# A change to a kernel

A Trainium2 kernel in raw Bass. Each change is traced through the code before it is run; then its result is given, and at the end why.

## The inputs

From the reference program:

~~~python
kernel_name = 'mk_adj_preln_d2_adj_r2_3a23d5'
_drawn_inputs = setup_inputs
def setup_inputs(seed: int=0):
    np.random.seed(seed)
    _w = jnp.asarray
    def _rec_inputs():
        import jax
        import jax.numpy as jnp
        _gk = jax.random.key(seed)
        x = -0.000929 + 1 * jax.random.normal(jax.random.fold_in(_gk, 1), (4096, 128), jnp.float32)
        _a = jax.random.bernoulli(jax.random.fold_in(_gk, 2), 0.00390625, (4096, 4096))
        _a = jnp.logical_or(_a, jnp.eye(4096, dtype=bool))
        _af = _a.astype(jnp.float32)
        adj = _af
        return (x, adj)
    x, adj = _rec_inputs()
    def _L0_gnn_setup():
        import jax, jax.numpy as jnp
        import numpy as np
        N, DIN, DOUT = (4096, 128, 128)
        NEG = -9000000000000000.0
        ALPHA = 0.2
        key = jax.random.key(seed)
        kx, ka, kw, ks, kr = jax.random.split(key, 5)
        X = jax.random.normal(kx, (N, DIN), dtype=jnp.float32)
        A = (jax.random.uniform(ka, (N, N)) < 0.01).astype(jnp.float32)
        A = A.at[jnp.arange(N), jnp.arange(N)].set(1.0)
        lim_w = float(np.sqrt(6.0 / (DIN + DOUT)))
        W = jax.random.uniform(kw, (DOUT, DIN), jnp.float32, -lim_w, lim_w)
        b = jnp.zeros((DOUT,), jnp.float32)
        lim_a = float(np.sqrt(6.0 / (DOUT + 1)))
        a_s = jax.random.uniform(ks, (DOUT, 1), jnp.float32, -lim_a, lim_a)
        a_r = jax.random.uniform(kr, (DOUT, 1), jnp.float32, -lim_a, lim_a)
        return {'X': X, 'A': A, 'W': W, 'b': b, 'a_s': a_s, 'a_r': a_r}
    _L0_gnn_all = _L0_gnn_setup()
    _L0_gnn_in = {k: v for k, v in _L0_gnn_all.items() if k in ('W', 'b', 'a_s', 'a_r')}
    del _L0_gnn_all
    def _L1_gnn_setup():
        import jax, jax.numpy as jnp
        import numpy as np
        N, D = (4096, 128)
        EDGE_PROB = 0.005
        COS_EPS = 1e-08
        key = jax.random.key(seed)
        kx, ka = jax.random.split(key)
        x = jax.random.normal(kx, (N, D), dtype=jnp.float32)
        adj = (jax.random.uniform(ka, (N, N)) < EDGE_PROB).astype(jnp.float32)
        return {'t': jnp.float32(0.0), 'x': x, 'adj': adj, 'alpha': jnp.float32(0.5), 'beta': jnp.float32(1.0)}
    _L1_gnn_all = _L1_gnn_setup()
    _L1_gnn_in = {k: v for k, v in _L1_gnn_all.items() if k in ('t', 'alpha', 'beta')}
    del _L1_gnn_all
    return {'x': x, 'adj': adj, 'L0_gnn_W': _L0_gnn_in['W'], 'L0_gnn_b': _L0_gnn_in['b'], 'L0_gnn_a_s': _L0_gnn_in['a_s'], 'L0_gnn_a_r': _L0_gnn_in['a_r'], 'L1_gnn_t': _L1_gnn_in['t'], 'L1_gnn_alpha': _L1_gnn_in['alpha'], 'L1_gnn_beta': _L1_gnn_in['beta']}
def setup_inputs(seed=0):
    import zlib
    import numpy as np
    out = dict(_drawn_inputs(seed))
    spreads = {'L0_gnn_b': (0.0, 0.1)}
    factors = {}
    for name, (base, spread) in spreads.items():
        noise = np.random.default_rng([zlib.crc32(name.encode()), seed]).standard_normal(out[name].shape)
        drawn = base * np.exp(spread * noise) if base else spread * noise
        out[name] = jnp.asarray(drawn.astype(out[name].dtype))
    for name, factor in factors.items():
        out[name] = (out[name] * factor).astype(out[name].dtype)
    return out
~~~

## The kernel

This version passes the check below. Parts that the changes do not touch are left out, as marked.

~~~python
from contextlib import ExitStack
import concourse.bass as bass
from concourse import mybir
ALU = mybir.AluOpType
ACT = mybir.ActivationFunctionType
F32 = mybir.dt.float32
F16 = mybir.dt.float16
BF16 = mybir.dt.bfloat16
U8 = mybir.dt.uint8
U16 = mybir.dt.uint16
AX = mybir.AxisListType
P = 128
SLOPE = 0.2
LN_EPS = 1e-5
COS_EPS = 1e-8
HN_SCALE = 256.0
DH_SCALE = 1024.0
H_SCALE = 64.0
EDGE = 4.0
Y_SCALE = 16.0
def gat_then_cosine_diffusion(nc, x, adjT, WT, params, out):
    N, D = x.shape
    T = N // P
    CW = 1024
    C = N // CW
    R = CW // P
    HW = CW // 2
    RH = R // 2
    A = D + 1
    BK = 3
    NT = C * T
    SLOTS = 4
    ASLOTS = 4
    TP = T // 2
    assert D == P and N == C * CW
    assert T * EDGE < 256
    def bank(r):
        return r // BK, (r % BK) * A
    BANKS = [(k, min(BK, R - BK * k)) for k in range((R + BK - 1) // BK)]
    def wait(engine, semaphore, value):
        if not (isinstance(value, int) and value <= 0):
            engine.wait_ge(semaphore, value)
    with ExitStack() as ctx:
        def sb(name, shape, dt=F32):
            return ctx.enter_context(nc.sbuf_tensor(name, shape, dt))
        def sem(name):
            return ctx.enter_context(nc.semaphore(name))
        adj8 = sb("adj8", [P, NT, CW], U8)
# ... lines 49 to 52 left out
        wt = sb("wt", [P, 2, CW])
# ... lines 54 to 64 left out
        dis = sb("dis", [P, T])
# ... lines 66 to 69 left out
        disd = sb("disd", [P, T])
# ... lines 71 to 76 left out
        def col(k):
            return sc[:, k:k + 1]
        def row(ap, t):
            return ap[:, bass.ds(t, 1), :].squeeze(1)
        def flat(ap):
            return ap.rearrange("p a b -> p (a b)")
        SHIFT = 16
# ... lines 84 to 96 left out
        wtr = wk[:, 4 * P + 8:4 * P + 8 + A]
        ws_sb = wk[:, 6 * P:7 * P]
        adj_pairs = flat(adj8[:, :, :]).bitcast(U16).rearrange("p (n i) -> p n i", i=HW)
        dh = flat(stage[:, :, :]).bitcast(F16).rearrange("p (t k d) -> p t k d", k=2, d=D)
        yp = flat(stage[:, 0:2, :]).bitcast(F16).rearrange("p (b k i) -> p b k i", b=2, k=2)
        fin = flat(stage[:, 2:4, :])[:, 0:R * A].rearrange("p (r a) -> p r a", a=A)
        hnT = flat(gbuf[:, :, :])[:, 0:N].bitcast(F16).rearrange("p (k i) -> p k i", k=2)
        hn = flat(degs[:, :, :]).bitcast(F32).rearrange("p (t d) -> p t d", d=D)
        tot = degb[:, :].bitcast(F32)[:, 0:A]
        a16 = flat(wt[:, :, :]).bitcast(BF16).rearrange("p (s i) -> p s i", s=2 * ASLOTS)
        hparts = wt[:, 1, :].bitcast(F16).rearrange("p (k t d) -> p k t d", k=2, d=D)
        ps = ctx.enter_context(nc.psum_tensor("ps", [P, 8, 512], F32))
        def area(k):
            return flat(ps[:, 2 * k:2 * k + 2, :])
        def first_bank(c):
            return 4 * (c % 2)
        def acc(fb, r, width):
            b, o = bank(r)
            return ps[:, fb + b, o:o + width]
        def accs(fb, k, n):
            return ps[:, fb + k, 0:n * A].rearrange("p (r a) -> p r a", a=A)
        THIRD_UNTIL = 14
        def buffers(n):
            return 3 if n < (C - 1) * T + THIRD_UNTIL else 2
        def weights(n):
            b = n % buffers(n)
            return wt3 if b == 2 else wt[:, b, :]
# ... lines 124 to 129 left out
        pow_done = sem("pow_done")
# ... lines 131 to 151 left out
        p_used = sem("p_used")
        count_step = sem("count_step")
        degb_ready = sem("degb_ready")
        deg_psum = sem("deg_psum")
        acc_free = sem("acc_free")
        h1_ready = sem("h1_ready")
        ssq_ready = sem("ssq_ready")
        dh_hi = sem("dh_hi")
        dh_lo = sem("dh_lo")
        a16_dve = sem("a16_dve")
        a16_act = sem("a16_act")
        a16_used = sem("a16_used")
        d_free = [sem(f"d_free{k}") for k in range(2)]
        d_step = sem("d_step")
        hn_ready = sem("hn_ready")
        hnT_psum = sem("hnT_psum")
        hnT_hi = sem("hnT_hi")
        hnT_lo = sem("hnT_lo")
        hp_hi = sem("hp_hi")
        hp_ready = sem("hp_ready")
        tot_psum = sem("tot_psum")
# ... lines 173 to 182 left out
        xt = x.rearrange("(t p) d -> p t d", p=P)
        ot = out.rearrange("(t p) d -> p t d", p=P)
        at = adjT.rearrange("(t p) (c i) -> c t p i", p=P, i=CW)
        POW_LN0 = [q + 1 for q in range(C)]
        def POW_DIS(c):
            return C + 2 * c + 1
        def POW_LN1(c):
            return C + 2 * c + 2
        POW_NORM = (3 * C + 1, 3 * C + 2)
        FIRST_GROUPS = [(hf, 2 * q + g) for q in range(T // (2 * ASLOTS)) for hf in range(2) for g in range(2)]
        FIRST_DONE = [ASLOTS * (1 + max(k for k, (h, _) in enumerate(FIRST_GROUPS) if h == hf)) for hf in range(2)]
        def last(c):
            return isinstance(c, int) and c == C - 1
        def a16_slot(c, hf, g, s, place):
            if place is None:
                return s, (2 * c + hf) * T + g * ASLOTS + s - (ASLOTS - 1)
            return (place % 2) * ASLOTS + s, (place - 2) * ASLOTS + s + 1
        H_BANK = (4, 4, 0, 4)
        G_PARTS = [(0, 2), (2, R)] + [(q * R, (q + 1) * R) for q in range(1, C)]
        block = ctx.enter_context(nc.Block())
        @block.sync
        def _(sp):
            sp.dma_start(par_sb, params).then_inc(w_loaded, 16)
            sp.dma_start(wtr[:, 0:D], WT).then_inc(w_loaded, 16)
            for q in range(C):
                sp.dma_start(res[:, q * R:(q + 1) * R, :], xt[:, q * R:(q + 1) * R, :]).then_inc(x_loaded[q], 16)
            def load(c, g, first):
                for s in range(SLOTS):
                    if not first:
                        sp.wait_ge(adj_kept, c * T + g * SLOTS + s - (SLOTS - 1))
                    sp.dma_start(stage[:, s, :], at[c, g * SLOTS + s]).then_inc(stage_loaded[s], 16)
# ... lines 214 to 225 left out
        def _(pool):
# ... lines 227 to 240 left out
            for k, (dst, src, w) in enumerate(asks):
                pool.wait_ge(pow_asked, k + 1)
                nc.gpsimd.tensor_tensor(dst[:, w], pow_in[:, src, w], half[:, w], ALU.pow).then_inc(pow_done, 1)
        @block.scalar
        def _(act):
            def normalize(dst, t):
                return nc.scalar.activation(dst, res[:, t, :], ACT.Relu, bias=nmr[:, t:t + 1], scale=rstd[:, t:t + 1])
            act.wait_ge(wprod_ready, 1)
            nc.scalar.activation(wtr[:, D:A], ps[:, 7, 128:129], ACT.Copy).then_inc(wprod_kept, 1)
            nc.scalar.activation(brow[:, D:A], ps[:, 7, 130:131], ACT.Copy).then_inc(wprod_kept, 1)
            nc.scalar.activation(col(C_BAS), ps[:, 7, 131:132], ACT.Copy).then_inc(wprod_kept, 1)
            nc.scalar.activation(ws_sb, ps[:, 7, 0:P], ACT.Copy).then_inc(wprod_kept, 1)
            nc.scalar.activation(col(C_EMA), alpha, ACT.Exp, scale=-1.0).then_inc(scal_ready, 1)
            def keep(g, slots=range(SLOTS)):
                for s in slots:
                    act.wait_ge(stage_loaded[s], 16 * g + 16)
                    nc.scalar.activation(adj8[:, g * SLOTS + s, :], stage[:, s, :], ACT.Copy,
                                         scale=EDGE).then_inc(adj_kept, 1)
            def norm0(q):
                act.wait_ge(nmr_ready, q + 1)
                for t in range(q * R, (q + 1) * R):
                    ins = normalize(h0[:, t, :], t)
                ins.then_inc(h0_ready[q], 1)
            def keep_h0T(q):
                act.wait_ge(h0T_psum, q + 1)
                nc.scalar.activation(h0T[:, q * CW:(q + 1) * CW], area(q % 2), ACT.Copy).then_inc(h0T_ready, 1)
            norm0(0)
            keep(0, (0,))
# ... lines 269 to 277 left out
            def c_exp(q):
                act.wait_ge(s_psum, q + 1)
                nc.scalar.activation(cb[:, q * CW:(q + 1) * CW], area(0 if q == 0 else 2), ACT.Exp, bias=col(C_MBS),
                                     scale=-(1 - SLOPE)).then_inc(c_raw, 1)
            GC = T // SLOTS
# ... lines 283 to 287 left out
            for q in range(1, C):
                with act.Fori(3 * q - 1, 3 * q + 2) as g:
                    keep(g)
                c_exp(q)
            def norm1(c, rows=range(R)):
                act.wait_ge(nmr_ready, 3 + c)
                for r in rows:
                    ins = normalize(h1[:, c * R + r, :], c * R + r)
                if R - 1 in rows:
                    ins.then_inc(h1_ready, 1)
            AHEAD = 5
            with act.Fori(3 * C - 1, GC + AHEAD) as g:
                keep(g)
            act.wait_ge(g_ready, len(G_PARTS))
            for c in range(C - 1):
                norm1(c)
                with act.Fori((c + 1) * GC + AHEAD, min((c + 2) * GC + AHEAD, C * GC - 1)) as g:
                    keep(g)
            act.wait_ge(p_used, (C - 1) * T + THIRD_UNTIL)
            keep(C * GC - 1)
            def dis_h(q, rows=range(R)):
                act.wait_ge(pow_done, POW_DIS(q))
                for r in rows:
                    t = q * R + r
                    ins = nc.scalar.activation(dh[:, t, 0, :], h1[:, t, :], ACT.Copy, scale=dis[:, t:t + 1])
                if R - 1 in rows:
                    ins.then_inc(dh_hi, 1)
            def squares(q):
                act.wait_ge(h1_ready, q + 1)
                if q >= 1:
                    act.wait_ge(ssq_ready, q)
                squared = area(1 if q < C - 1 else 2)
                for t in range(R):
                    ins = nc.scalar.activation(squared[:, t * D:(t + 1) * D], h1[:, q * R + t, :], ACT.Square,
                                               accum_out=ssq[:, q * R + t:q * R + t + 1])
                ins.then_inc(ssq_ready, 1)
            act.wait_ge(adj_kept, NT)
            for q in range(C - 1):
                dis_h(q)
            act.wait_ge(acc_free, C - 1)
            for q in range(C - 1):
                squares(q)
            def widen(c, hf, g, place=None):
                for s in range(ASLOTS // 2, ASLOTS):
                    slot, used = a16_slot(c, hf, g, s, place)
                    wait(act, a16_used, used)
                    nc.scalar.activation(a16[:, slot, :], adj8[:, c * T + g * ASLOTS + s, hf * HW:(hf + 1) * HW],
                                         ACT.Copy).then_inc(a16_act, 1)
            def make_hn(c, hf):
                for t in range(RH):
                    tile = c * R + hf * RH + t
                    ins = nc.scalar.activation(hn[:, t, :], row(h1, tile), ACT.Copy, scale=invn[:, bass.ds(tile, 1)])
                ins.then_inc(hn_ready, 1)
            def hnT_high(sub, hf):
                act.wait_ge(hnT_psum, sub)
                w = bass.ds((sub - 1) * HW, HW)
                nc.scalar.activation(hnT[:, 0, w], ps[:, 4 + hf, :], ACT.Copy).then_inc(hnT_hi, 1)
            def high_hp(c):
                nc.scalar.activation(hparts[:, 0, :, :], h1[:, bass.ds(c * R, R), :], ACT.Copy,
                                     scale=H_SCALE).then_inc(hp_hi, 1)
            def beside_diffusion(c, hf):
                widen(c, hf, 0)
                hnT_high(2 * c + hf, 1 - hf)
                for g in range(1, GC):
                    widen(c, hf, g)
                    if g == 3:
                        make_hn(c, hf)
                    if g == 4 and hf == 0:
                        high_hp(c - 1)
                    if g == 4 and hf == 1 and last(c):
                        high_hp(c)
            for place, (hf, g) in enumerate(FIRST_GROUPS):
                if place < 2:
                    act.wait_ge(p_used, NT - 1 + place)
                if place == 6:
                    norm1(C - 1, range(R // 2))
                if place == 7:
                    norm1(C - 1, range(R // 2, R))
                if place == 8:
                    act.wait_ge(h1_ready, C)
                    dis_h(C - 1, range(R // 2))
                if place == 9:
                    dis_h(C - 1, range(R // 2, R))
                if place == 10:
                    squares(C - 1)
                if place == 11:
                    act.wait_ge(pow_done, POW_NORM[0])
                    act.wait_ge(degb_ready, C)
                    make_hn(0, 0)
                widen(0, hf, g, place)
            hnT_high(1, 0)
            make_hn(0, 1)
            act.wait_ge(pow_done, POW_NORM[1])
            with act.Fori(1, C - 1) as c:
                beside_diffusion(c, 0)
                beside_diffusion(c, 1)
            beside_diffusion(C - 1, 0)
            beside_diffusion(C - 1, 1)
            hnT_high(2 * C, 1)
            def expo(n, par):
                act.wait_ge(z_ready, n + 1)
                nc.scalar.activation(area(par), area(par), ACT.Exp, bias=col(C_NB),
                                     scale=col(C_BSC)).then_inc(q_ready, 1)
            def y_high(n, par):
                act.wait_ge(y_ready, n + 1)
                wait(act, y_used, n - 1)
                nc.scalar.activation(yp[:, par, 0, :], wt[:, par, :], ACT.Copy,
                                     scale=Y_SCALE).then_inc(yhi_ready, 1)
            act.wait_ge(a16_used, 2 * NT)
            expo(0, 0)
            expo(1, 1)
            y_high(0, 0)
            expo(2, 0)
            y_high(1, 1)
            def keep_sums(c):
                wait(act, out_ready, c)
                for k, n in BANKS:
                    if k < len(BANKS) - 1:
                        act.wait_ge(sums_ready, c * (len(BANKS) - 1) + k + 1)
                    else:
                        act.wait_ge(y_used, (c + 1) * T)
                    nc.scalar.activation(fin[:, k * BK:k * BK + n, :], accs(4, k, n), ACT.Copy).then_inc(sums_kept, 1)
            for c in range(C):
                if c >= 1:
# ... lines 412 to 425 left out
        def _(pe):
# ... lines 427 to 431 left out
            def keep_clock(n):
                for _ in range(n):
                    pe.matmul(ps[:, 3, 0:P], ones16[:, :], ones16[:, :], start=True, stop=True)
            def turn_h0(q):
                pe.wait_ge(h0_ready[q], 1)
                if q >= 2:
                    pe.wait_ge(h0T_ready, q - 1)
                for t in range(R):
                    mm = pe.transpose(area(q % 2)[:, t * P:(t + 1) * P], h0[:, q * R + t, :], ident[:, :])
                mm.then_inc(h0T_psum, 1)
            def project(q):
                pe.wait_ge(h0T_ready, q + 1)
                if q == 0:
                    pe.wait_ge(wprod_kept, 4)
                if q == 2:
                    pe.wait_ge(h0T_ready, C)
                elif q >= 1:
                    pe.wait_ge(H_kept, (q + 1) // 2)
                for t in range(R):
                    mm = pe.matmul(acc(H_BANK[q], t, A), h0T[:, (q * R + t) * P:(q * R + t + 1) * P], wtr,
                                   start=True, stop=True)
                mm.then_inc(H_psum, 1)
            def scores(q, parts=range(CW // 512)):
                for f in parts:
                    mm = pe.matmul(ps[:, (0 if q == 0 else 4) + f, :], ws_sb,
                                   h0T[:, q * CW + f * 512:q * CW + (f + 1) * 512], start=True, stop=True)
                if CW // 512 - 1 in parts:
                    mm.then_inc(s_psum, 1)
            keep_clock(110)
            turn_h0(0)
# ... lines 462 to 477 left out
            def attend(c, k, k0=0):
                fb = first_bank(c)
                for t in (2 * k, 2 * k + 1):
                    n = c * T + t
                    pe.wait_ge(p_ready, 2 * k0 + n + 1)
                    for r in range(R):
                        mm = pe.matmul(acc(fb, r, A), weights(n)[:, r * P:(r + 1) * P], row(gbuf, 2 * k0 + t),
                                       start=t == 0 and isinstance(k0, int) and r % BK == 0, stop=False,
                                       skip_group_check=True)
                    mm.then_inc(p_used, 1)
            def attend_three(c, k, k0=0):
                for m in range(k, k + 3):
                    attend(c, m, k0)
            def degrees(c):
                pe.wait_ge(degb_ready, c + 1)
                for r in range(R):
                    mm = pe.matmul(ps[:, first_bank(c) + 3, r:r + 1], degb[:, r * P:(r + 1) * P], onesb[:, 0:1],
                                   start=r == 0, stop=r == R - 1, skip_group_check=True)
                mm.then_inc(deg_psum, 1)
            for c in range(C):
                if c == 0:
# ... lines 499 to 511 left out
                else:
                    if c == 1:
                        pe.wait_ge(c_raw, C)
                    else:
                        pe.wait_ge(acc_free, c - 1)
                    for k in range(4):
                        attend(c, k)
                        if k == 1:
                            degrees(c - 1)
                    done = 4
                    if c == C - 1:
                        attend_three(c, done)
                        done = THIRD_UNTIL // 2
                with pe.Fori(0, (TP - done) // 3) as kk:
                    attend_three(c, done, 3 * kk)
            degrees(C - 1)
            def diffuse(c, hf, t, place=None):
                s = t % ASLOTS
                if place is None:
                    slot, before = s, (2 * c + hf) * (T // 2) + (t - s) // 2
                else:
                    slot, before = (place % 2) * ASLOTS + s, place * (ASLOTS // 2)
                pe.wait_ge(a16_dve if s < ASLOTS // 2 else a16_act, before + s % (ASLOTS // 2) + 1)
                if t % R == 0:
                    pe.wait_ge(dh_lo, t // R + 1)
                for r in range(RH):
                    mm = pe.matmul(ps[:, 2 * hf + r // 2, (r % 2) * 2 * D:(r % 2 + 1) * 2 * D],
                                   a16[:, slot, r * P:(r + 1) * P], dh[:, t, :, :].rearrange("p k d -> p (k d)"),
                                   start=t == 0 and r % 2 == 0, stop=t == T - 1, skip_group_check=True)
                mm.then_inc(a16_used, 1)
            def turn_hn(c, hf):
                pe.wait_ge(hn_ready, 2 * c + hf + 1)
                for t in range(RH):
                    mm = pe.transpose(ps[:, 4 + hf, t * P:(t + 1) * P], hn[:, t, :], ident[:, :])
                mm.then_inc(hnT_psum, 1)
            def diffuse_half(c, hf):
                pe.wait_ge(d_free[hf], c)
                for t in range(T - ASLOTS):
                    diffuse(c, hf, t)
                turn_hn(c, hf)
                for t in range(T - ASLOTS, T):
                    diffuse(c, hf, t)
            pe.wait_ge(acc_free, C - 1)
            pe.wait_ge(ssq_ready, C - 1)
            for k, (hf, g) in enumerate(FIRST_GROUPS):
                for s in range(ASLOTS):
                    diffuse(0, hf, g * ASLOTS + s, k)
                if g == T // ASLOTS - 1:
                    turn_hn(0, hf)
            with pe.Fori(1, C) as c:
                diffuse_half(c, 0)
                diffuse_half(c, 1)
            def cosine(c, t, n, par):
                wait(pe, y_ready, n - 1)
                if isinstance(n, int) and n < 2:
                    pe.wait_ge(d_free[par], C)
                for a, b in ((0, 0), (0, 1), (1, 0)):
                    for f in range(CW // 512):
                        mm = pe.matmul(ps[:, 2 * par + f, :], hnT[:, a, bass.ds(t * P, P)],
                                       hnT[:, b, bass.ds(c * CW + f * 512, 512)],
                                       start=(a, b) == (0, 0), stop=a == 1, skip_group_check=True)
                mm.then_inc(z_ready, 1)
            def weigh(t, n, par, c=None):
                first, last = c is not None and t == 0, c is not None and t == T - 1
                pe.wait_ge(ylo_ready, n + 1)
                for r in range(R):
                    if first and r % BK == 0:
                        wait(pe, sums_kept, ((c - 1) * len(BANKS) + r // BK + 1) if c >= 1 else 0)
                    hi, lo = (yp[:, par, k, r * P:(r + 1) * P] for k in range(2))
                    pe.matmul(acc(4, r, A), hi, hp[:, t, 0:A], start=first and r % BK == 0, stop=False,
# ... lines 582 to 584 left out
                    if last and r % BK == BK - 1:
                        mm.then_inc(sums_ready, 1)
                mm.then_inc(y_used, 1)
            def sum_h1(tiles):
                for t in tiles:
                    pe.matmul(ps[:, 7, 0:A], ones16[:, :], hp[:, t, 0:A], start=(t == 0), stop=False,
                              skip_group_check=True)
                    mm = pe.matmul(ps[:, 7, 0:D], ones16[:, :], hp[:, t, A:A + D], start=False, stop=(t == T - 1),
                                   skip_group_check=True)
                if T - 1 in tiles:
                    mm.then_inc(tot_psum, 1)
            cosine(0, 0, 0, 0)
            pe.wait_ge(hp_ready, C)
            sum_h1(range(10))
            cosine(0, 1, 1, 1)
# ... lines 600 to 602 left out
            AHEAD = 3
# ... lines 604 to 620 left out
        def _(dve):
            class Chain:
                def __init__(self, semaphore, base=0):
                    self.semaphore, self.base, self.k = semaphore, base, 0
                def link(self, ins):
                    self.k += 1
                    ins.then_inc(self.semaphore, 1)
                    dve.wait_ge(self.semaphore, self.base + self.k)
            pro = Chain(dve_step)
            def row_stats(c, rows):
                for t in rows:
                    ins = nc.vector.bn_stats(bst[:, t, :], res[:, c * R + t, :])
                pro.link(ins)
            def ask_rstd(c, m=0):
                for t in range(R):
                    ins = nc.vector.bn_aggr(mv[:, m, t, :], bst[:, t, :])
                pro.link(ins)
                nc.vector.tensor_scalar(pow_in[:, 0, c * R:(c + 1) * R], mv[:, m, :, 1], LN_EPS, None,
                                        ALU.add).then_inc(pow_asked, 1)
            def statistics(c, m=0):
                row_stats(c, range(R))
                ask_rstd(c, m)
            def mean_shift(c, answer, m=0):
                dve.wait_ge(pow_done, answer)
                w = slice(c * R, (c + 1) * R)
                nc.vector.scalar_tensor_tensor(out=nmr[:, w], in0=mv[:, m, :, 0], scalar=-1.0, in1=rstd[:, w],
                                               op0=ALU.mult, op1=ALU.mult).then_inc(nmr_ready, 1)
            def center(q, m):
                w = slice(q * R, (q + 1) * R)
                pro.link(nc.vector.tensor_tensor(h0[:, w, :], res[:, w, :],
                                                 mv[:, m, :, 0:1].broadcast_to([P, R, D]), ALU.subtract))
            def norm0(q):
                dve.wait_ge(pow_done, POW_LN0[q])
                w = slice(q * R, (q + 1) * R)
                nc.vector.scalar_tensor_tensor(
                    out=h0[:, w, :], in0=h0[:, w, :], scalar=0.0, in1=rstd[:, w].unsqueeze(2).broadcast_to([P, R, D]),
                    op0=ALU.max, op1=ALU.mult).then_inc(h0_ready[q], 1)
            def keep_H(q):
                dve.wait_ge(H_psum, q + 1)
                for k, n in BANKS:
                    t0 = q * R + k * BK
                    ins = nc.vector.tensor_tensor(gbuf[:, t0:t0 + n, :], accs(H_BANK[q], k, n),
                                                  brow.unsqueeze(1).broadcast_to([P, n, A]), ALU.add)
                ins.then_inc(H_kept, 1)
# ... lines 665 to 696 left out
            def keep_last(k, n):
                t0 = (C - 1) * R + k * BK
                return nc.vector.tensor_tensor(gbuf[:, t0:t0 + n, 0:D], accs(H_BANK[-1], k, n)[:, :, 0:D],
                                               brow[:, 0:D].unsqueeze(1).broadcast_to([P, n, D]), ALU.add)
# ... lines 701 to 710 left out
            def scale_H(part):
                t0, t1 = G_PARTS[part]
                nc.vector.tensor_tensor(gbuf[:, t0:t1, 0:D], gbuf[:, t0:t1, 0:D],
                                        gj[:, t0:t1].unsqueeze(2).broadcast_to([P, t1 - t0, D]), ALU.mult)
                nc.vector.tensor_copy(gbuf[:, t0:t1, D], gj[:, t0:t1]).then_inc(g_ready, 1)
            def cap_c(q):
                dve.wait_ge(c_raw, q + 1)
                w = slice(q * CW, (q + 1) * CW)
                nc.vector.tensor_scalar(cb[:, w], cb[:, w], 1.0, None, ALU.min).then_inc(c_ready, 1)
            def edge_weights(c, t, t0=0):
                n = c * T + t
                dve.wait_ge(adj_kept, t0 + n + 1)
                wait(dve, p_used, t0 + n + 1 - buffers(n))
                nc.vector.scalar_tensor_tensor(out=weights(n), in0=cb[:, c * CW:(c + 1) * CW],
                                               scalar=vj[:, bass.ds(t0 + t, 1)], in1=row(adj8, t0 + n),
                                               op0=ALU.max, op1=ALU.mult).then_inc(p_ready, 1)
            def count_edges(c, k, k0=0):
                m = k0 + c * TP + k
                if isinstance(k0, int) and k == 0:
                    return
                if isinstance(k0, int) and k == 1:
                    wait(dve, degb_ready, c)
                    before = adj_pairs[:, 2 * m - 2:2 * m, :]
                else:
                    dve.wait_ge(count_step, m - 1)
                    before = degs[:, :, :]
                nc.vector.tensor_tensor(degs[:, :, :], before, adj_pairs[:, bass.ds(2 * m, 2), :],
                                        ALU.add).then_inc(count_step, 1)
            def sum_counts(c):
                dve.wait_ge(count_step, (c + 1) * TP - 1)
                wait(dve, deg_psum, c)
                even, odd = (degs[:, k, :].bitcast(U8) for k in range(2))
                nc.vector.tensor_tensor(degb[:, :], even, odd, ALU.add).then_inc(degb_ready, 1)
                dve.sem_inc(count_step, 1)
            def edge_pair(c, k, k0=0):
                edge_weights(c, 2 * k, 2 * k0)
                edge_weights(c, 2 * k + 1, 2 * k0)
                count_edges(c, k, k0)
            def edge_pairs(c, done, until=TP):
                with dve.Fori(0, (until - done) // 3) as kk:
                    for k in range(done, done + 3):
                        edge_pair(c, k, 3 * kk)
            def ask_dis(c):
                dve.wait_ge(deg_psum, c + 1)
                nc.vector.tensor_scalar(pow_in[:, 1, c * R:(c + 1) * R], ps[:, first_bank(c) + 3, 0:R], EDGE,
                                        1.0 / (EDGE * DH_SCALE ** 2), ALU.max, ALU.mult).then_inc(pow_asked, 1)
            def invert_den(c):
                dve.wait_ge(p_used, (c + 1) * T)
                for k, n in BANKS:
                    ins = nc.vector.reciprocal(rden[:, k * BK:k * BK + n], accs(first_bank(c), k, n)[:, :, D])
                pro.link(ins)
            def add_attention(c, rows):
                for r in rows:
                    dst = res[:, c * R + r, :]
                    ins = nc.vector.scalar_tensor_tensor(out=dst, in0=acc(first_bank(c), r, D), scalar=rden[:, r:r + 1],
                                                         in1=dst, op0=ALU.mult, op1=ALU.add)
                if R - 1 in rows:
                    ins.then_inc(acc_free, 1)
            def dis_h_low(q, rows=range(R)):
                dve.wait_ge(dh_hi, q + 1)
                for t in rows:
                    t += q * R
                    ins = nc.vector.scalar_tensor_tensor(out=dh[:, t, 1, :], in0=h1[:, t, :], scalar=dis[:, t:t + 1],
                                                         in1=dh[:, t, 0, :], op0=ALU.mult, op1=ALU.subtract)
                if R - 1 in rows:
                    ins.then_inc(dh_lo, 1)
# ... lines 777 to 792 left out
            for c in range(1, C):
# ... lines 794 to 803 left out
                ask_dis(c - 1)
                dve.wait_ge(acc_free, c)
                row_stats(c - 1, low)
                edge_pair(c, 4)
# ... lines 808 to 814 left out
                    edge_pairs(c, 7)
            edge_pairs(C - 1, THIRD_UNTIL // 2, 13)
            for k in (13, 14):
                for t in (2 * k, 2 * k + 1):
                    edge_weights(C - 1, t)
                    dis_h_low(0, range(2 * (t - 26), 2 * (t - 25)))
                count_edges(C - 1, k)
            edge_pair(C - 1, 15)
            sum_counts(C - 1)
            def widen(c, hf, g, place=None):
                for s in range(ASLOTS // 2):
                    slot, used = a16_slot(c, hf, g, s, place)
                    wait(dve, a16_used, used)
                    nc.vector.tensor_copy(a16[:, slot, :],
                                          adj8[:, c * T + g * ASLOTS + s, hf * HW:(hf + 1) * HW]).then_inc(a16_dve, 1)
            def take_diffusion(chain, c, hf, part):
                dve.wait_ge(a16_used, FIRST_DONE[hf] if isinstance(c, int) and c == 0 else (2 * c + hf + 1) * T)
                for r in range(RH):
                    tile = c * R + hf * RH + r
                    o = (r % 2) * 2 * D + part * D
                    ins = nc.vector.scalar_tensor_tensor(
                        out=row(res, tile), in0=ps[:, 2 * hf + r // 2, o:o + D], scalar=disd[:, bass.ds(tile, 1)],
                        in1=row(res, tile), op0=ALU.mult, op1=ALU.add)
                if part:
                    chain.link(ins)
                else:
                    ins.then_inc(d_free[hf], 1)
            def hnT_low(sub, hf):
                dve.wait_ge(hnT_hi, sub)
                w = bass.ds((sub - 1) * HW, HW)
                nc.vector.tensor_tensor(hnT[:, 1, w], ps[:, 4 + hf, :], hnT[:, 0, w], ALU.subtract).then_inc(hnT_lo, 1)
            def drop_h1(chain, c):
                w = bass.ds(c * R, R)
                chain.link(nc.vector.scalar_tensor_tensor(out=res[:, w, :], in0=h1[:, w, :], scalar=col(C_MSIG),
                                                          in1=res[:, w, :], op0=ALU.mult, op1=ALU.add))
            def split_h1(chain, c):
                w = bass.ds(c * R, R)
                dve.wait_ge(hp_hi, c + 1)
                chain.link(nc.vector.scalar_tensor_tensor(out=hparts[:, 1, :, :], in0=h1[:, w, :], scalar=H_SCALE,
                                                          in1=hparts[:, 0, :, :], op0=ALU.mult, op1=ALU.subtract))
            def place_hp(c):
                w = bass.ds(c * R, R)
                nc.vector.tensor_copy(hp[:, w, D], hcol[:, :])
                nc.vector.tensor_copy(hp[:, w, 0:D], hparts[:, 0, :, :])
                nc.vector.tensor_copy(hp[:, w, A:A + D], hparts[:, 1, :, :]).then_inc(hp_ready, 1)
            def beside_diffusion(chain, c, hf):
                sub = 2 * c + hf
                for g in range(T // ASLOTS):
                    widen(c, hf, g)
                    if g == 1:
                        hnT_low(sub, 1 - hf)
                    if g == 2:
                        take_diffusion(chain, c - 1 + hf, 1 - hf, 1)
                    if g == 3:
                        take_diffusion(chain, c - 1 + hf, 1 - hf, 0)
                    if g == 4 and hf == 0:
                        drop_h1(chain, c)
                    if g == 5 and (hf == 0 or last(c)):
                        split_h1(chain, c if hf else c - 1)
                    if g == 6 and (hf == 0 or last(c)):
                        place_hp(c if hf else c - 1)
            def ask_norms(which, w):
                dve.wait_ge(ssq_ready, C - 1 + which)
                nc.vector.tensor_scalar(pow_in[:, 2, w], ssq[:, w], COS_EPS ** 2, 1.0 / HN_SCALE ** 2,
                                        ALU.max, ALU.mult).then_inc(pow_asked, 1)
            for place, (hf, g) in enumerate(FIRST_GROUPS):
                if place < 2:
                    dve.wait_ge(p_used, NT - 1 + place)
                widen(0, hf, g, place)
                if place == 0:
                    dis_h_low(1)
                if place == 1:
                    invert_den(C - 1)
                    add_attention(C - 1, low)
                if place == 2:
                    ask_dis(C - 1)
                    add_attention(C - 1, high)
                if place == 3:
                    dve.wait_ge(acc_free, C)
                    row_stats(C - 1, range(R))
                if place == 4:
                    ask_rstd(C - 1)
                    ask_norms(0, slice(0, T - R))
                if place == 5:
                    dis_h_low(2, low)
                    mean_shift(C - 1, POW_LN1(C - 1))
                if place == 6:
                    dis_h_low(2, high)
                if place == 7:
                    pro.link(nc.vector.tensor_scalar(disd[:, :], dis[:, :], 1.0 / (EDGE * DH_SCALE ** 2), None,
                                                     ALU.mult))
                    drop_h1(pro, 0)
                if place == 9:
                    dis_h_low(C - 1)
                if place == 11:
                    ask_norms(1, slice(T - R, T))
            hnT_low(1, 0)
            take_diffusion(pro, 0, 0, 1)
            take_diffusion(pro, 0, 0, 0)
            with dve.Fori(1, C - 1) as c:
                chain = Chain(d_step, (c - 1) * 4)
                beside_diffusion(chain, c, 0)
                beside_diffusion(chain, c, 1)
            beside_diffusion(pro, C - 1, 0)
            beside_diffusion(pro, C - 1, 1)
# ... lines 920 to 922 left out
            def mask(n, par):
                dve.wait_ge(q_ready, n + 1)
                wait(dve, ylo_ready, n - 1)
                nc.vector.scalar_tensor_tensor(out=wt[:, par, :], in0=area(par), scalar=col(C_E0),
                                               in1=adj8[:, n, :], op0=ALU.subtract, op1=ALU.mult).then_inc(y_ready, 1)
            def y_low(n, par):
                dve.wait_ge(yhi_ready, n + 1)
                nc.vector.scalar_tensor_tensor(out=yp[:, par, 1, :], in0=wt[:, par, :], scalar=Y_SCALE,
                                               in1=yp[:, par, 0, :], op0=ALU.mult,
                                               op1=ALU.subtract).then_inc(ylo_ready, 1)
# ... lines 933 to 942 left out
            def add_tot(c, rows):
                dve.wait_ge(sums_kept, (c + 1) * len(BANKS))
                w = slice(rows[0], rows[-1] + 1)
                pro.link(nc.vector.tensor_tensor(fin[:, w, :], fin[:, w, :],
                                                 tot[:, :].unsqueeze(1).broadcast_to([P, len(rows), A]), ALU.add))
            def invert_sums():
                pro.link(nc.vector.reciprocal(rden[:, :], fin[:, :, D]))
                pro.link(nc.vector.tensor_scalar(rden[:, :], rden[:, :], col(C_SIG), None, ALU.mult))
            def finish(c, rows):
                for r in rows:
                    dst = res[:, c * R + r, :]
                    ins = nc.vector.scalar_tensor_tensor(out=dst, in0=fin[:, r, 0:D], scalar=rden[:, r:r + 1],
                                                         in1=dst, op0=ALU.mult, op1=ALU.add)
                if R - 1 in rows or c == C - 1:
                    ins.then_inc(out_ready, 1)
            def mask_pair(k):
                mask(2 * k + 1, 1)
                y_low(2 * k, 0)
                mask(2 * k + 2, 0)
                y_low(2 * k + 1, 1)
# ... lines 963 to 994 left out
def kernel(**inputs):
# ... lines 996 to 1002 left out
    W = _np.asarray(inputs["L0_gnn_W"])
# ... lines 1004 to 1012 left out
    args = [nc.dram_tensor(k, v.shape, _mybir.dt.from_np(v.dtype), kind="ExternalInput").ap()
            for k, v in arrays.items()]
    args.append(nc.dram_tensor("out", x.shape, _mybir.dt.from_np(x.dtype), kind="ExternalOutput").ap())
# ... lines 1016 to 1019 left out
~~~

## The check

Each version is built for the chip and then run in the instruction-level simulator with its race detector on. The run must end, and the outputs must be finite and agree with the reference within bounds. A version can fail by a data race, a semaphore race, a deadlock, NaN or inf, wrong values, a read of memory that it has not written, or a refusal by the build. The simulator fills memory that was never written with NaN and refuses most reads of bytes that still belong to an earlier tile.

## Change 1, to the kernel above

~~~diff
--- before.py
+++ after.py
@@ -8,6 +8,7 @@
 BF16 = mybir.dt.bfloat16
 U8 = mybir.dt.uint8
 U16 = mybir.dt.uint16
+F8 = mybir.dt.float8e5
 AX = mybir.AxisListType
 P = 128
 SLOPE = 0.2
@@ -17,6 +18,7 @@
 DH_SCALE = 1024.0
 H_SCALE = 64.0
 EDGE = 4.0
+EDGE_F8 = 2.0 ** -14
 Y_SCALE = 16.0
 def gat_then_cosine_diffusion(nc, x, adjT, WT, params, out):
     N, D = x.shape
@@ -30,7 +32,7 @@
     BK = 3
     NT = C * T
     SLOTS = 4
-    ASLOTS = 4
+    GROUP = 4
     TP = T // 2
     assert D == P and N == C * CW
     assert T * EDGE < 256
@@ -103,7 +105,6 @@
         hnT = flat(gbuf[:, :, :])[:, 0:N].bitcast(F16).rearrange("p (k i) -> p k i", k=2)
         hn = flat(degs[:, :, :]).bitcast(F32).rearrange("p (t d) -> p t d", d=D)
         tot = degb[:, :].bitcast(F32)[:, 0:A]
-        a16 = flat(wt[:, :, :]).bitcast(BF16).rearrange("p (s i) -> p s i", s=2 * ASLOTS)
         hparts = wt[:, 1, :].bitcast(F16).rearrange("p (k t d) -> p k t d", k=2, d=D)
         ps = ctx.enter_context(nc.psum_tensor("ps", [P, 8, 512], F32))
         def area(k):
@@ -158,9 +159,7 @@
         ssq_ready = sem("ssq_ready")
         dh_hi = sem("dh_hi")
         dh_lo = sem("dh_lo")
-        a16_dve = sem("a16_dve")
-        a16_act = sem("a16_act")
-        a16_used = sem("a16_used")
+        d_psum = [sem(f"d_psum{k}") for k in range(2)]
         d_free = [sem(f"d_free{k}") for k in range(2)]
         d_step = sem("d_step")
         hn_ready = sem("hn_ready")
@@ -189,14 +188,9 @@
         def POW_LN1(c):
             return C + 2 * c + 2
         POW_NORM = (3 * C + 1, 3 * C + 2)
-        FIRST_GROUPS = [(hf, 2 * q + g) for q in range(T // (2 * ASLOTS)) for hf in range(2) for g in range(2)]
-        FIRST_DONE = [ASLOTS * (1 + max(k for k, (h, _) in enumerate(FIRST_GROUPS) if h == hf)) for hf in range(2)]
+        FIRST_GROUPS = [(hf, 2 * q + g) for q in range(T // (2 * GROUP)) for hf in range(2) for g in range(2)]
         def last(c):
             return isinstance(c, int) and c == C - 1
-        def a16_slot(c, hf, g, s, place):
-            if place is None:
-                return s, (2 * c + hf) * T + g * ASLOTS + s - (ASLOTS - 1)
-            return (place % 2) * ASLOTS + s, (place - 2) * ASLOTS + s + 1
         H_BANK = (4, 4, 0, 4)
         G_PARTS = [(0, 2), (2, R)] + [(q * R, (q + 1) * R) for q in range(1, C)]
         block = ctx.enter_context(nc.Block())
@@ -327,12 +321,6 @@
             act.wait_ge(acc_free, C - 1)
             for q in range(C - 1):
                 squares(q)
-            def widen(c, hf, g, place=None):
-                for s in range(ASLOTS // 2, ASLOTS):
-                    slot, used = a16_slot(c, hf, g, s, place)
-                    wait(act, a16_used, used)
-                    nc.scalar.activation(a16[:, slot, :], adj8[:, c * T + g * ASLOTS + s, hf * HW:(hf + 1) * HW],
-                                         ACT.Copy).then_inc(a16_act, 1)
             def make_hn(c, hf):
                 for t in range(RH):
                     tile = c * R + hf * RH + t
@@ -343,46 +331,29 @@
                 w = bass.ds((sub - 1) * HW, HW)
                 nc.scalar.activation(hnT[:, 0, w], ps[:, 4 + hf, :], ACT.Copy).then_inc(hnT_hi, 1)
             def high_hp(c):
+                wait(act, hp_ready, c)
                 nc.scalar.activation(hparts[:, 0, :, :], h1[:, bass.ds(c * R, R), :], ACT.Copy,
                                      scale=H_SCALE).then_inc(hp_hi, 1)
             def beside_diffusion(c, hf):
-                widen(c, hf, 0)
                 hnT_high(2 * c + hf, 1 - hf)
-                for g in range(1, GC):
-                    widen(c, hf, g)
-                    if g == 3:
-                        make_hn(c, hf)
-                    if g == 4 and hf == 0:
-                        high_hp(c - 1)
-                    if g == 4 and hf == 1 and last(c):
-                        high_hp(c)
-            for place, (hf, g) in enumerate(FIRST_GROUPS):
-                if place < 2:
-                    act.wait_ge(p_used, NT - 1 + place)
-                if place == 6:
-                    norm1(C - 1, range(R // 2))
-                if place == 7:
-                    norm1(C - 1, range(R // 2, R))
-                if place == 8:
-                    act.wait_ge(h1_ready, C)
-                    dis_h(C - 1, range(R // 2))
-                if place == 9:
-                    dis_h(C - 1, range(R // 2, R))
-                if place == 10:
-                    squares(C - 1)
-                if place == 11:
-                    act.wait_ge(pow_done, POW_NORM[0])
-                    act.wait_ge(degb_ready, C)
-                    make_hn(0, 0)
-                widen(0, hf, g, place)
+                make_hn(c, hf)
+                if hf == 0:
+                    high_hp(c - 1)
+                if hf == 1 and last(c):
+                    high_hp(c)
+            norm1(C - 1)
+            act.wait_ge(h1_ready, C)
+            dis_h(C - 1)
+            squares(C - 1)
+            act.wait_ge(pow_done, POW_NORM[0])
+            act.wait_ge(degb_ready, C)
+            make_hn(0, 0)
             hnT_high(1, 0)
             make_hn(0, 1)
             act.wait_ge(pow_done, POW_NORM[1])
-            with act.Fori(1, C - 1) as c:
+            for c in range(1, C):
                 beside_diffusion(c, 0)
                 beside_diffusion(c, 1)
-            beside_diffusion(C - 1, 0)
-            beside_diffusion(C - 1, 1)
             hnT_high(2 * C, 1)
             def expo(n, par):
                 act.wait_ge(z_ready, n + 1)
@@ -393,7 +364,6 @@
                 wait(act, y_used, n - 1)
                 nc.scalar.activation(yp[:, par, 0, :], wt[:, par, :], ACT.Copy,
                                      scale=Y_SCALE).then_inc(yhi_ready, 1)
-            act.wait_ge(a16_used, 2 * NT)
             expo(0, 0)
             expo(1, 1)
             y_high(0, 0)
@@ -525,20 +495,16 @@
                 with pe.Fori(0, (TP - done) // 3) as kk:
                     attend_three(c, done, 3 * kk)
             degrees(C - 1)
-            def diffuse(c, hf, t, place=None):
-                s = t % ASLOTS
-                if place is None:
-                    slot, before = s, (2 * c + hf) * (T // 2) + (t - s) // 2
-                else:
-                    slot, before = (place % 2) * ASLOTS + s, place * (ASLOTS // 2)
-                pe.wait_ge(a16_dve if s < ASLOTS // 2 else a16_act, before + s % (ASLOTS // 2) + 1)
+            def diffuse(c, hf, t):
                 if t % R == 0:
                     pe.wait_ge(dh_lo, t // R + 1)
+                edges = adj8[:, c * T + t, hf * HW:(hf + 1) * HW].bitcast(F8)
                 for r in range(RH):
                     mm = pe.matmul(ps[:, 2 * hf + r // 2, (r % 2) * 2 * D:(r % 2 + 1) * 2 * D],
-                                   a16[:, slot, r * P:(r + 1) * P], dh[:, t, :, :].rearrange("p k d -> p (k d)"),
+                                   edges[:, r * P:(r + 1) * P], dh[:, t, :, :].rearrange("p k d -> p (k d)"),
                                    start=t == 0 and r % 2 == 0, stop=t == T - 1, skip_group_check=True)
-                mm.then_inc(a16_used, 1)
+                if t == T - 1:
+                    mm.then_inc(d_psum[hf], 1)
             def turn_hn(c, hf):
                 pe.wait_ge(hn_ready, 2 * c + hf + 1)
                 for t in range(RH):
@@ -546,19 +512,19 @@
                 mm.then_inc(hnT_psum, 1)
             def diffuse_half(c, hf):
                 pe.wait_ge(d_free[hf], c)
-                for t in range(T - ASLOTS):
+                for t in range(T - GROUP):
                     diffuse(c, hf, t)
                 turn_hn(c, hf)
-                for t in range(T - ASLOTS, T):
+                for t in range(T - GROUP, T):
                     diffuse(c, hf, t)
             pe.wait_ge(acc_free, C - 1)
             pe.wait_ge(ssq_ready, C - 1)
-            for k, (hf, g) in enumerate(FIRST_GROUPS):
-                for s in range(ASLOTS):
-                    diffuse(0, hf, g * ASLOTS + s, k)
-                if g == T // ASLOTS - 1:
+            for hf, g in FIRST_GROUPS:
+                for t in range(g * GROUP, (g + 1) * GROUP):
+                    diffuse(0, hf, t)
+                if g == T // GROUP - 1:
                     turn_hn(0, hf)
-            with pe.Fori(1, C) as c:
+            for c in range(1, C):
                 diffuse_half(c, 0)
                 diffuse_half(c, 1)
             def cosine(c, t, n, par):
@@ -821,14 +787,8 @@
                 count_edges(C - 1, k)
             edge_pair(C - 1, 15)
             sum_counts(C - 1)
-            def widen(c, hf, g, place=None):
-                for s in range(ASLOTS // 2):
-                    slot, used = a16_slot(c, hf, g, s, place)
-                    wait(dve, a16_used, used)
-                    nc.vector.tensor_copy(a16[:, slot, :],
-                                          adj8[:, c * T + g * ASLOTS + s, hf * HW:(hf + 1) * HW]).then_inc(a16_dve, 1)
             def take_diffusion(chain, c, hf, part):
-                dve.wait_ge(a16_used, FIRST_DONE[hf] if isinstance(c, int) and c == 0 else (2 * c + hf + 1) * T)
+                dve.wait_ge(d_psum[hf], c + 1)
                 for r in range(RH):
                     tile = c * R + hf * RH + r
                     o = (r % 2) * 2 * D + part * D
@@ -859,55 +819,34 @@
                 nc.vector.tensor_copy(hp[:, w, A:A + D], hparts[:, 1, :, :]).then_inc(hp_ready, 1)
             def beside_diffusion(chain, c, hf):
                 sub = 2 * c + hf
-                for g in range(T // ASLOTS):
-                    widen(c, hf, g)
-                    if g == 1:
-                        hnT_low(sub, 1 - hf)
-                    if g == 2:
-                        take_diffusion(chain, c - 1 + hf, 1 - hf, 1)
-                    if g == 3:
-                        take_diffusion(chain, c - 1 + hf, 1 - hf, 0)
-                    if g == 4 and hf == 0:
-                        drop_h1(chain, c)
-                    if g == 5 and (hf == 0 or last(c)):
-                        split_h1(chain, c if hf else c - 1)
-                    if g == 6 and (hf == 0 or last(c)):
-                        place_hp(c if hf else c - 1)
+                hnT_low(sub, 1 - hf)
+                take_diffusion(chain, c - 1 + hf, 1 - hf, 1)
+                take_diffusion(chain, c - 1 + hf, 1 - hf, 0)
+                if hf == 0:
+                    drop_h1(chain, c)
+                if hf == 0 or last(c):
+                    split_h1(chain, c if hf else c - 1)
+                    place_hp(c if hf else c - 1)
             def ask_norms(which, w):
                 dve.wait_ge(ssq_ready, C - 1 + which)
                 nc.vector.tensor_scalar(pow_in[:, 2, w], ssq[:, w], COS_EPS ** 2, 1.0 / HN_SCALE ** 2,
                                         ALU.max, ALU.mult).then_inc(pow_asked, 1)
-            for place, (hf, g) in enumerate(FIRST_GROUPS):
-                if place < 2:
-                    dve.wait_ge(p_used, NT - 1 + place)
-                widen(0, hf, g, place)
-                if place == 0:
-                    dis_h_low(1)
-                if place == 1:
-                    invert_den(C - 1)
-                    add_attention(C - 1, low)
-                if place == 2:
-                    ask_dis(C - 1)
-                    add_attention(C - 1, high)
-                if place == 3:
-                    dve.wait_ge(acc_free, C)
-                    row_stats(C - 1, range(R))
-                if place == 4:
-                    ask_rstd(C - 1)
-                    ask_norms(0, slice(0, T - R))
-                if place == 5:
-                    dis_h_low(2, low)
-                    mean_shift(C - 1, POW_LN1(C - 1))
-                if place == 6:
-                    dis_h_low(2, high)
-                if place == 7:
-                    pro.link(nc.vector.tensor_scalar(disd[:, :], dis[:, :], 1.0 / (EDGE * DH_SCALE ** 2), None,
-                                                     ALU.mult))
-                    drop_h1(pro, 0)
-                if place == 9:
-                    dis_h_low(C - 1)
-                if place == 11:
-                    ask_norms(1, slice(T - R, T))
+            dis_h_low(1)
+            invert_den(C - 1)
+            add_attention(C - 1, low)
+            ask_dis(C - 1)
+            add_attention(C - 1, high)
+            dve.wait_ge(acc_free, C)
+            row_stats(C - 1, range(R))
+            ask_rstd(C - 1)
+            ask_norms(0, slice(0, T - R))
+            dis_h_low(2, low)
+            mean_shift(C - 1, POW_LN1(C - 1))
+            dis_h_low(2, high)
+            pro.link(nc.vector.tensor_scalar(disd[:, :], dis[:, :], 1.0 / (EDGE_F8 * DH_SCALE ** 2), None, ALU.mult))
+            drop_h1(pro, 0)
+            dis_h_low(C - 1)
+            ask_norms(1, slice(T - R, T))
             hnT_low(1, 0)
             take_diffusion(pro, 0, 0, 1)
             take_diffusion(pro, 0, 0, 0)
~~~

### Trace

1. The hunks, in order.
 - `F8 = mybir.dt.float8e5` and `EDGE_F8 = 2.0 ** -14` are new; `ASLOTS` becomes `GROUP`, still 4.
 - The view `a16` over `wt` goes. Semaphores `a16_dve`, `a16_act` and `a16_used` go; `d_psum[0..1]` arrive. `FIRST_DONE` and `a16_slot` go.
 - Scalar: `widen` goes, with its `p_used` and `a16_used` waits; `high_hp` gains `wait(act, hp_ready, c)`; the place ladder becomes straight code; `Fori` becomes a Python loop; the `a16_used, 2 * NT` wait goes.
 - Tensor: `diffuse` reads `adj8` bitcast to F8 as the stationary operand and increments `d_psum[hf]` at `t == T - 1`; its `Fori` is unrolled.
 - Vector: `widen` goes, with its waits; `take_diffusion` waits on `d_psum[hf]`; the ladders become straight code; `disd` uses `EDGE_F8`.

2. Do the bytes mean what the scale says? `keep` stores the 0/1 adjacency times `EDGE`, so each byte is 0 or 4. As e5m2, 4 is 0 00001 00: exponent field 1, bias 15, mantissa 0, hence 2^-14, the smallest normal value. It equals `EDGE_F8`, and byte 0 is 0.0. `ask_dis` makes `dis` 1024/sqrt(deg), still from `EDGE`, since degrees are counted on the integer bytes. The PSUM sum is 2^-14 times the 1024-scaled products, and `disd` divides by 2^-14 · 1024². The result is the normalised sum, and fp32 PSUM holds such small numbers without trouble.

3. Are the operands legal? Slice `edges[:, r * P:(r + 1) * P]` is [128, 128] one-byte elements, which may start at any byte. The moving operand is [128, 256] F16. Output is 256 fp32, two per bank, with `start` only for even r at t = 0, as the zero-region rule needs. The old pair was BF16 with F16, so unlike 16-bit types were already accepted. The Trainium skill's tensor page names fp8e5 as a matmul type; it does not state whether fp8 may meet fp16 outside DoubleRow. The bitcast keeps the element size. Some risk stays on the dtype pairing and on the name `float8e5`.

4. Who orders `adj8` before the tensor engine now that the copies are gone? `diffuse` at t = 0 waits `dh_lo >= 1`. That comes from `dis_h_low(0)`, which waits `dh_hi >= 1`, set by `dis_h(0)` after `act.wait_ge(adj_kept, NT)`. All 128 tiles are therefore written. Nothing printed writes `adj8` afterwards.

5. `d_psum` by hand, C = 4, T = 32. Each (c, hf) increments `d_psum[hf]` once, after its last matmul; matmuls complete in program order. c = 0: `take_diffusion(pro, 0, 0, ...)` waits `d_psum[0] >= 1`. Vector trip c = 1: hf = 0 takes (0, 1), waiting `d_psum[1] >= 1`; hf = 1 takes (1, 0), waiting `d_psum[0] >= 2`. c = 3, hf = 1 takes (3, 0), waiting 4. The counts agree. With the loop register the value is c + 1, plain arithmetic.

6. Could PSUM banks 0–3 be overwritten early? `diffuse_half(c, hf)` waits `d_free[hf] >= c`, incremented after part 0, itself after the linked part 1. `diffuse_half(3, 1)` needs 3, which comes from take (2, 1) in vector `beside_diffusion(3, 0)`. First use of these banks is still behind `acc_free, C - 1` and `ssq_ready, C - 1`.

7. Banks 4 and 5 at the transposes: `turn_hn(1, 0)` writes bank 4, which `hnT_high(1, 0)` and `hnT_low(1, 0)` read. The tensor engine has passed `d_free[0] >= 1`, set by vector work behind `hnT_low(1, 0)`, which waited for `hnT_hi >= 1`. `turn_hn(1, 1)` writes bank 5 after `d_free[1] >= 1`; take (0, 1) follows `hnT_low(2, 1)`. `turn_hn(2, 0)` needs `d_free[0] >= 2`, after `hnT_low(3, 0)`. `squares(C - 1)` writes banks 4–5 before `make_hn(0, 0)` on the same engine, so `hn_ready >= 1` covers it; its own start follows `nmr_ready >= 6`, behind `add_attention(C - 1, high)`.

8. `hn` is one [128, 4, 128] buffer. `make_hn(0, 1)` follows `hnT_high(1, 0)`, which waits `hnT_psum >= 1`, so the transposes have read it. `make_hn(1, 0)` follows the wait for 2, and `make_hn(3, 1)` the wait for 7. The alias with `degs` is covered by `degb_ready, C`.

9. Does the removal of `p_used` waits expose `wt`? Neither engine writes `wt` in the first phase now. The first write is `high_hp(0)` into `wt[:, 1, :]`, after `hnT_psum >= 2`, behind every attention matmul in tensor order. `invert_den` keeps its own `p_used` wait of 128.

10. `hparts` reuse was formerly paced by copies. `high_hp(1)` now waits `hp_ready >= 1`, incremented by `place_hp(0)` after its last copy. `split_h1(1)` waits `hp_hi >= 2`, so it also follows those reads. `high_hp(3)` waits 3, met by vector `beside_diffusion(3, 0)`.

11. Can the new wait close a cycle? Take `high_hp(3)`: it needs `place_hp(2)`, which needs `hnT_hi >= 6`, `d_psum[1] >= 3` and `hp_hi >= 3`. Scalar has already issued `hnT_high(6, 1)`, `make_hn(2, 1)` and `high_hp(2)`. Tensor's (2, 1) half needs `hn_ready >= 6` and `d_free[1] >= 2`, both earlier. Before it, `hnT_high(7, 0)` needs `hn_ready >= 7`, given by `make_hn(3, 0)`, and `d_free[0] >= 3`, from vector `beside_diffusion(2, 1)`. No cycle there. For c = 1 the new wait's value is 0 and is skipped.

12. The first phase: scalar `norm1(3)` waits `nmr_ready >= 6`; vector reaches `mean_shift(3)` after `ask_dis(3)`, `ask_rstd(3)` and `ask_norms(0)`, needing only attention, `degrees` and `ssq_ready >= 3`, already issued, and `dh_hi` 2 and 3. Then `dis_h(3)` gives `dh_hi` 4, freeing `dis_h_low(3)`; `squares(3)` frees `ask_norms(1)`. Power requests keep their order, 11 through 14. Tensor stalls at t = 24 until `dh_lo >= 4`, which arrives without needing tensor work. `turn_hn(0, 0)` then gets `hn_ready` 1.

13. Same-engine read-after-write with fillers gone: `norm1(3)` to `dis_h(3)` has the `h1_ready` wait. `take_diffusion` part 1 to part 0, `drop_h1` and `split_h1` to `place_hp` are linked. `disd` is linked before use, and its `dis` input is behind `pow_done` 12. Links per vector `Fori` trip remain four: two part-1 takes, one drop, one split, matching `(c - 1) * 4`.

14. The removed `a16_used, 2 * NT` wait on scalar: `expo(0, 0)` waits `z_ready >= 1`, behind all diffusion in tensor order; `y_high` overwrites part of `dh` only after `y_ready`, later still. `mask(1, 1)` overwrites `hparts` after `q_ready >= 2`, which comes from `expo(1, 1)` behind `cosine(0, 1)`, and the tensor engine issues that behind its wait for `hp_ready >= C`, the last `place_hp`. Lines 920–922 and the tails of the final phase are left out; nothing is concluded from them.

15. Weighing: no fault found. The riskiest new access is the tensor read of `adj8` as F8, ordered by `pe.wait_ge(dh_lo, t // R + 1)` through `act.wait_ge(adj_kept, NT)`, with its value matched by `EDGE_F8`. What remains is a possible build refusal of fp8 beside fp16, which no printed line suggests. The forecast is a pass.

Verdict before the run: it passes the check (chance of passing: 80 in 100).

### Result

The version passed the check. It also gave the right result on a Trainium2 chip.

## Why change 1 passed

A near version failed with a data race:

~~~text
RaceCondition: Single-core race (core 0)
WRITE(wt) without proper synchronization with prior op READ(wt) which is DVE instruction #484, but this WRITE is only synchronized with DVE instructions through #480.
Prior Instruction I-6837 : DVE TensorCopy out=[dt.float16@cbuf_set:R[DVE_tmp_6840][[8256, 128], [257, 8], [1, 128]]] in=[dt.float16@wt_set+2048:[[4096, 128], [1, 1024]]] 
Current Instruction I-813 : ACT Activation out=[dt.float16@wt_set+2048:[[4096, 128], [1, 1024]]] in=[dt.float32@cbuf_set:R[Activation_tmp_811][[4128, 128], [1, 1024]], 0, 64, 0] func=ActivationFunctionType.Copy  update:S[hp_hi]++1
~~~

From that version to this one:

~~~diff
--- before.py
+++ after.py
@@ -332,4 +332,5 @@
                 nc.scalar.activation(hnT[:, 0, w], ps[:, 4 + hf, :], ACT.Copy).then_inc(hnT_hi, 1)
             def high_hp(c):
+                wait(act, hp_ready, c)
                 nc.scalar.activation(hparts[:, 0, :, :], h1[:, bass.ds(c * R, R), :], ACT.Copy,
                                      scale=H_SCALE).then_inc(hp_hi, 1)
@@ -351,9 +352,7 @@
             make_hn(0, 1)
             act.wait_ge(pow_done, POW_NORM[1])
-            with act.Fori(1, C - 1) as c:
+            for c in range(1, C):
                 beside_diffusion(c, 0)
                 beside_diffusion(c, 1)
-            beside_diffusion(C - 1, 0)
-            beside_diffusion(C - 1, 1)
             hnT_high(2 * C, 1)
             def expo(n, par):
~~~

The tightest spot is the reuse of `hparts[:, 0]`. Scalar's `high_hp` overwrites it each trip, while vector's `place_hp` still has to copy the previous trip's values into `hp`. The removed `widen` code used to pace this: scalar waited on `a16_used`, tensor on `a16_dve`, and vector's later copies came after `place_hp`. Without it, `high_hp(c)` for c = 1 and 2 is ordered only by `hnT_high(2 * (c + 1), 1)`. That leads through `turn_hn(c, 1)` to `d_free[1] >= c`, set by the vector's `take_diffusion(..., c - 1, 1, 0)`, which vector issues before `place_hp(c - 1)`.

The near version's message shows this gap. The read is a vector copy from the start of `wt[:, 1, :]`, the write is the activation with `hp_hi`, and the ordering reaches #480 against #484. The printed order gives the same distance: after the `d_free` instruction come `drop_h1`, `split_h1`, the `hcol` copy, then the copy of `hparts[:, 0]`.

`wait(act, hp_ready, c)` closes it, since `hp_ready` is incremented on the last copy of `place_hp`. The deciding rule comes from the code and the message: an overwrite must wait for the reader's completion. The near version on a chip was not run.

Elsewhere the byte 4 read as e5m2 is 2^-14, which `EDGE_F8` undoes.

The trace in hindsight. The forecast was right. Step 10 decided it: it saw that the copies had paced `hparts` and that `high_hp(1)` now waits for `place_hp(0)`; step 11 then showed that the wait closes no cycle, with `high_hp(3)` needing 3 and `place_hp(2)` reachable. The result settles the doubt of step 3: the build took `float8e5` beside fp16, and the chip run gave right values, so the reading of byte 4 in step 2 holds there too. Step 14 left the unprinted lines of the final phase open and drew nothing from them.

To carry over. When a change removes copies whose semaphores also paced two engines, list each reused buffer and check that its next writer still waits, directly or through other engines, for an increment on the last reader or on a later compute instruction of that reader's engine, not only for an earlier instruction on that reader's queue.
